# A change to a kernel

A Trainium2 kernel in Tile. Each change is traced through the code before it is run; then its result is given, and at the end why.

## The inputs

The reference program's inputs, by name, type and shape:

~~~text
x: float32 [4, 256, 56, 56]
L0_conv_w1: float32 [32, 256]
L0_conv_b1: float32 [32]
L0_conv_w2: float32 [32, 256]
L0_conv_b2: float32 [32]
L0_conv_w3: float32 [256, 256]
L0_conv_b3: float32 [256]
L0_conv_wp: float32 [2, 2]
L0_conv_bp: float32 [2]
L0_conv_bn1_g: float32 [34]
L0_conv_bn1_b: float32 [34]
L0_conv_bn1_m: float32 [34]
L0_conv_bn1_v: float32 [34]
L0_conv_cw1: float32 [32, 34]
L0_conv_bn2_g: float32 [32]
L0_conv_bn2_b: float32 [32]
L0_conv_bn2_m: float32 [32]
L0_conv_bn2_v: float32 [32]
L0_conv_cw2: float32 [32, 32]
L0_conv_cb2: float32 [32]
L1_attn_qkv_w: float32 [768, 256]
L1_attn_qkv_b: float32 [768]
L1_attn_proj_w: float32 [256, 256]
L1_attn_proj_b: float32 [256]
L1_ffn_attention_mask: float32 [8, 1, 1, 4096]
L1_ffn_wr: float32 [256, 1]
L1_ffn_br: float32 [1]
L1_ffn_w1: float32 [256, 1024]
L1_ffn_b1: float32 [1024]
L1_ffn_w2: float32 [1024, 256]
L1_ffn_b2: float32 [256]
~~~

## The kernel

This version passes the check below. Parts that the changes do not touch are left out, as marked.

~~~python
from contextlib import ExitStack
import concourse.bass as bass
import concourse.tile as tile
from concourse import mybir
from concourse._compat import with_exitstack
F32 = mybir.dt.float32
BF16 = mybir.dt.bfloat16
F32R = mybir.dt.float32r
AF = mybir.ActivationFunctionType
ALU = mybir.AluOpType
AX = mybir.AxisListType
PSUM = bass.MemoryType.PSUM
DRAM = bass.MemoryType.DRAM
P = 128
NB = 4
C = 256
H = W = 56
HW = H * W
KS = 7
PAD = 3
KK = KS * KS
WP = W + 2 * PAD
REL = 32
SH = 8
BN_EPS = GN_EPS = 1e-5
LN_EPS = 1e-5
NH = 8
DH = 32
SCALE = DH**-0.5
CSHIFT = 5.0
FF = 4 * C
TOPK = int(0.5 * HW) - 1
CH = 8 * W
NCH = HW // CH
NT = (HW + P - 1) // P
UR = 4
UF = UR * W
NU = H // UR
NR = KS + 6
POOL_ROUNDS = (2, 5, 8, 11)
COLS = (
# ... lines 42 to 47 left out
COL = {name: i for i, name in enumerate(COLS)}
def view(t, offset, dims):
    return bass.AP(t.tensor, t.offset + offset, [list(t.ap[0])] + [list(d) for d in dims])
def bn_affine(nc, pool, par, n, eps, tag):
    s = pool.tile([n, 1], F32, tag=f"{tag}s", name=f"{tag}s")
    nc.scalar.activation(s, par[:, 3:4], AF.Sqrt, bias=eps)
    nc.vector.reciprocal(s, s)
    nc.vector.tensor_tensor(s, s, par[:, 0:1], ALU.mult)
    t = pool.tile([n, 1], F32, tag=f"{tag}t", name=f"{tag}t")
    nc.vector.tensor_tensor(t, s, par[:, 2:3], ALU.mult)
    nc.vector.tensor_tensor(t, par[:, 1:2], t, ALU.subtract)
    return s, t
def split(nc, h, l, x):
    nc.vector.tensor_copy(h, x)
    nc.gpsimd.tensor_tensor(l, x, h.bitcast(F32), ALU.subtract)
@with_exitstack
def conv_layer(ctx: ExitStack, tc: tile.TileContext, d, xs: bass.AP):
    nc = tc.nc
    x = d["x"]
    const = ctx.enter_context(tc.tile_pool(name="conv_const", bufs=1))
    dram = ctx.enter_context(tc.tile_pool(name="conv_dram", bufs=1, space=DRAM))
    RW = SH * WP
    x3d = [dram.tile([WP, REL, RW], F32, name=f"x3d{n}") for n in range(NB)]
    a1d = [dram.tile([REL, HW], F32, name=f"a1d{n}") for n in range(NB)]
    a2d = [dram.tile([REL, WP * WP], F32, name=f"a2d{n}") for n in range(NB)]
    phl = dram.tile([2, 2, KS, KS, HW], F32, name="phl")
    posd = dram.tile([4, 4, 2, NR, HW], F32, name="posd")
    par = const.tile([P, len(COLS)], F32, name="par")
    nc.sync.dma_start(par, d["par"])
    gavg = const.tile([P, P], F32, name="gavg")
    nc.scalar.dma_start(gavg, d["gavg"])
    w12 = const.tile([P, 2, 2 * REL], F32, name="w12")
    nc.scalar.dma_start(w12, d["w12T"].rearrange("(c p) o -> p c o", p=P))
    w3 = const.tile([P, 2, C], F32, name="w3")
    nc.scalar.dma_start(w3, d["w3T"].rearrange("(c p) o -> p c o", p=P))
    cw1 = const.tile([P, P], F32, name="cw1")
    cw2 = const.tile([P, P], F32, name="cw2")
    stk = const.tile([P, 2, REL], F32, name="stk")
    eps = const.tile([P, 1], F32, name="eps")
    nc.vector.memset(eps, GN_EPS)
    cw1p = const.tile([P, P], F32R, name="cw1p")
    col = lambda name: par[:, COL[name] : COL[name] + 1]
    xp = ctx.enter_context(tc.tile_pool(name="x", bufs=3))
    sp = ctx.enter_context(tc.tile_pool(name="pre_small", bufs=2))
    stp = ctx.enter_context(tc.tile_pool(name="stag", bufs=2))
    mm = ctx.enter_context(tc.tile_pool(name="mm", bufs=2, space=PSUM))
    accp = ctx.enter_context(tc.tile_pool(name="acc", bufs=1, space=PSUM))
    def edges(rows):
        for i in range(PAD):
            for to, of in ((i, 2 * PAD - i), (WP - 1 - i, WP - 1 - 2 * PAD + i)):
                nc.gpsimd.tensor_copy(rows[..., to : to + 1], rows[..., of : of + 1])
    def padded_rows(q):
        yield PAD + 8 * q, 0, 8
        if q == 0:
            for i in range(PAD):
                yield i, PAD - i, 1
        if q == NCH - 1:
            for i in range(PAD):
                yield WP - 1 - i, 7 - PAD + i, 1
    s1, t1 = bn_affine(nc, const, par[:, 0:4], P, eps, "bn1")
    s2, t2 = bn_affine(nc, const, par[:, 4:8], P, eps, "bn2")
    sh = const.tile([P, 1], F32, name="sh")
    nc.vector.tensor_tensor(sh, s1, col("b12"), ALU.mult)
    nc.vector.tensor_tensor(sh[:REL], sh[:REL], t1[:REL], ALU.add)
    def load_x(n, q, at):
        t = xp.tile([P, 2, CH], F32, tag="x", name=f"x{at}{n}_{q}")
        nc.sync.dma_start(
            t, x[n, :, q * CH : (q + 1) * CH].rearrange("(c p) f -> p c f", p=P)
        )
        return t
    def prelude(n):
        st = sp.tile([P, 2, NCH, 6], F32, tag="st", name=f"st{n}")
        for q in range(NCH):
            t = load_x(n, q, "s")
            for c in range(2):
                nc.vector.bn_stats(st[:, c, q], t[:, c])
            yield
        mv = sp.tile([P, 2, 2], F32, tag="mv", name=f"mv{n}")
        for c in range(2):
            nc.vector.bn_aggr(mv[:, c], st[:, c].rearrange("p q s -> p (q s)"))
        pm = mm.tile([P, CH], F32, tag="p2", name=f"pm{n}")
        nc.tensor.matmul(pm[:, 0:2], gavg, mv[:, :, 0], start=True, stop=True)
        gm = sp.tile([P, 2], F32, tag="gm", name=f"gm{n}")
        nc.vector.tensor_copy(gm, pm[:, 0:2])
        dv = sp.tile([P, 2], F32, tag="dv", name=f"dv{n}")
# ... lines 133 to 135 left out
        pv = mm.tile([P, CH], F32, tag="p2", name=f"pv{n}")
        nc.tensor.matmul(pv[:, 0:2], gavg, dv, start=True, stop=True)
        rs = sp.tile([P, 2], F32, tag="rs", name=f"rs{n}")
# ... lines 139 to 141 left out
        for q in range(NCH):
# ... lines 143 to 149 left out
            pt = mm.tile([P, CH], F32, tag="p2", name=f"px{n}_{q}")
            for c in range(2):
                nc.tensor.matmul(pt[: 2 * REL], w12[:, c], xn[:, c], start=c == 0, stop=c == 1)
            sa = stp.tile([2 * REL, 8, WP], F32, tag="sa", name=f"sa{n}_{q}")
# ... lines 154 to 161 left out
            for to, of, k in padded_rows(q):
                nc.sync.dma_start(
                    a2d[n][:, to * WP : (to + k) * WP],
                    sa[REL:, of : of + k].rearrange("l h w -> l (h w)"),
                )
            for g in range(2):
                yield
                pt = mm.tile([P, CH], F32, tag="p2", name=f"p3_{n}_{q}_{g}")
                for c in range(2):
# ... lines 171 to 173 left out
                stag = stp.tile([P, 8, WP], F32, tag="stag", name=f"stag{n}_{q}_{g}")
# ... lines 175 to 179 left out
                for to, of, k in padded_rows(q):
                    nc.sync.dma_start(
                        x3d[n][to : to + k, g * REL // 2 : (g + 1) * REL // 2]
                        .rearrange("r l (s w) -> (l s) r w", w=WP),
                        stag[:, of : of + k],
                    )
            yield
    with ExitStack() as pre:
        pp = pre.enter_context(tc.tile_pool(name="pos", bufs=1))
        n2 = 2 * KK
        pposs = pp.tile([n2, 7], F32, name="pposs")
        nc.scalar.dma_start(pposs, d["par_pos"])
        tap = pp.tile([n2, 2, W], F32, name="tap")
        nc.scalar.dma_start(tap, d["tap"])
        mid = pp.tile([n2, 2, W], F32, name="mid")
        nc.scalar.dma_start(mid, d["mid"].to_broadcast([n2, 2, W]))
        wpos = pp.tile([P, P], F32, name="wpos")
        nc.scalar.dma_start(wpos, d["cw1_pos"])
        part = pp.tile([P, 2], F32, name="part")
        nc.scalar.dma_start(part, d["part"])
        nc.scalar.dma_start(cw1, d["cw1_diag"])
        nc.scalar.dma_start(cw2, d["cw2_diag"])
        nc.scalar.dma_start(stk, d["stack"])
        first = prelude(0)
        for _ in range(NCH):
            next(first)
        pos2 = []
        for i, loc in enumerate((mid, tap)):
            nc.vector.tensor_scalar(
                loc[:, 0], loc[:, 0], pposs[:, 4:5], pposs[:, 6:7], ALU.mult, ALU.add
            )
            nc.vector.tensor_scalar(loc[:, 1], loc[:, 1], pposs[:, 5:6], None, ALU.mult)
            t = pp.tile([n2, H, W], F32, name=f"pos2_{i}")
            nc.vector.tensor_tensor(
                t, view(loc, 0, [[0, H], [1, W]]), view(loc, W, [[1, H], [0, W]]), ALU.add
            )
            pos2.append(t)
        cen = pos2[0]
        sp1, tp1 = bn_affine(nc, const, pposs, n2, eps[:n2], "bnp")
        nc.vector.tensor_tensor(cen, cen, pos2[1], ALU.subtract)
        nc.scalar.activation(cen, cen, AF.Relu, bias=tp1, scale=sp1)
        ph = pp.tile([n2, HW], F32R, name="ph")
        pl = pp.tile([n2, HW], F32R, name="pl")
        cenf = cen.rearrange("p h w -> p (h w)")
        nc.vector.tensor_copy(ph, cenf)
        nc.vector.tensor_tensor(pl, cenf, ph.bitcast(F32), ALU.subtract)
        for i, t in enumerate((ph, pl)):
            nc.sync.dma_start(phl[i].rearrange("j a b f -> (j a b) f"), t.bitcast(F32))
        for j in range(2):
            for t in range(4):
                eng = nc.sync if t % 2 else nc.scalar
                src = phl[t % 2, j]
                eng.dma_start(posd[t, :, j, :KS], src[:, :4].rearrange("a b f -> b a f"))
                for i in range(2):
                    eng.dma_start(
                        posd[t, :, j, KS + 3 * i : KS + 3 * i + 3], src[3 * i : 3 * i + 4, 4:]
                    )
        wh = pp.tile([P, P], F32R, name="wh")
        wl = pp.tile([P, P], F32R, name="wl")
        split(nc, wh, wl, wpos)
        wt = pp.tile([P, P], F32, name="wt")
        nc.vector.tensor_scalar(wt, wh.bitcast(F32), part[:, 0:1], None, ALU.mult)
        nc.vector.scalar_tensor_tensor(
            cw1p, wl.bitcast(F32), part[:, 1:2], wt, ALU.mult, ALU.add
        )
    winp = ctx.enter_context(tc.tile_pool(name="window", bufs=2))
    yp = ctx.enter_context(tc.tile_pool(name="y", bufs=2))
    lp = ctx.enter_context(tc.tile_pool(name="logits", bufs=2))
    prp = ctx.enter_context(tc.tile_pool(name="prod", bufs=2))
    smp = ctx.enter_context(tc.tile_pool(name="soft", bufs=2))
    x_nat = x.rearrange("n (l s) f -> n l s f", s=SH)
    xs_nat = xs.rearrange("n (l s) f -> n l s f", s=SH)
    NH_, NV = UR + KS - 1, UR + PAD
    def relation(n, u):
        at = f"{n}_{u}"
        r0 = u * UR
        f = slice(u * UF, (u + 1) * UF)
        a1 = winp.tile([P, UF], F32, tag="a1", name=f"a1_{at}")
        nc.sync.dma_start(a1, a1d[n][:, f].unsqueeze(0).to_broadcast([4, REL, UF]))
        a2 = []
        for rows, step in ((NH_, 1), (NV, WP)):
            t = winp.tile([P, rows * WP], F32, tag=f"a2_{step}", name=f"a2_{step}_{at}")
            src = a2d[n]
            m = rows * WP - PAD
            o = PAD if step > 1 else 0
            nc.sync.dma_start(
                t[:, o : o + m],
                bass.AP(
                    src.tensor, src.offset + r0 * WP + o, [[step, 4], [WP * WP, REL], [1, m]]
                ),
            )
            a2.append(t)
        pos = winp.tile([P, 4, UF], F32R, tag="pos", name=f"pos_{at}")
        for i in range(0, NR, 4):
            k = min(4, NR - i)
            nc.sync.dma_start(
                pos[i // 4 * REL : (i // 4 + 1) * REL, :k].bitcast(F32),
                posd[:, :, :, i : i + k, f].rearrange("t g j r f -> (t g j) r f"),
            )
        y1 = yp.tile([P, NR, UF], F32, tag="y1", name=f"y1_{at}")
        for k0, k, t, o, step in (
            (0, KS, 0, 0, WP), (KS, 3, 1, 4, 1), (KS + 3, 3, 1, 3 * WP + 4, 1),
        ):
            nc.gpsimd.tensor_tensor(
                y1[:, k0 : k0 + k].rearrange("p k (h w) -> p k h w", w=W),
                view(a1, 0, [[0, k], [W, UR], [1, W]]),
                view(a2[t], o, [[step, k], [WP, UR], [1, W]]),
                ALU.subtract,
            )
        for k in (slice(0, KS), slice(KS, NR)):
            nc.scalar.activation(y1[:, k], y1[:, k], AF.Relu)
        return y1, pos
    def values(n, u):
        at = f"{n}_{u}"
        r0 = u * UR
        x3h = winp.tile([P, NH_, RW], F32, tag="x3h", name=f"x3h_{at}")
        x3v = winp.tile([P, NV, RW], F32, tag="x3v", name=f"x3v_{at}")
        for g in range(4):
            p = slice(g * REL, (g + 1) * REL)
            nc.sync.dma_start(
                x3h[p, :, : RW - g], x3d[n][r0 : r0 + NH_, :, g:].rearrange("r l f -> l r f")
            )
            nc.sync.dma_start(
                x3v[p], x3d[n][r0 + g : r0 + g + NV].rearrange("r l f -> l r f")
            )
        xr = smp.tile([P, SH, W], F32, tag="xr", name=f"xr_{at}")
        for c in range(UR):
            nc.sync.dma_start(
                xr[c * REL : (c + 1) * REL], x_nat[n, :, :, (r0 + c) * W : (r0 + c + 1) * W]
            )
        return x3h, x3v, xr
    def logits(n, u, y1, pos, out):
        at = f"{n}_{u}"
        lg = lp.tile([P, NR, UF], F32, tag="lg", name=f"lg_{at}")
        y1f, lgf = y1.rearrange("p k f -> p (k f)"), lg.rearrange("p k f -> p (k f)")
        chunks = [(i, min(2, NR - i)) for i in range(0, NR, 2)]
        def hidden(i, k):
            m = k * UF
            p1 = mm.tile([P, CH], F32, tag="p1", name=f"p1_{at}_{i}")
            nc.tensor.matmul(
                p1[:, :m], cw1, y1f[:, i * UF : i * UF + m], start=True, stop=False
            )
            r = slice(i // 4 * REL, (i // 4 + 1) * REL)
            nc.tensor.matmul(
                p1[:, :m], cw1p[r], pos[r, i % 4 : i % 4 + k].rearrange("p k f -> p (k f)"),
                start=False, stop=True,
            )
            y2 = yp.tile([P, CH], F32, tag="y2", name=f"y2_{at}_{i}")
            nc.scalar.activation(y2[:, :m], p1[:, :m], AF.Relu, bias=t2, scale=s2)
            return y2
        ahead = hidden(*chunks[0])
        for j, (i, k) in enumerate(chunks):
            yield
            m = k * UF
            y2, ahead = ahead, hidden(*chunks[j + 1]) if j + 1 < len(chunks) else None
            p2 = mm.tile([P, CH], F32, tag="p2", name=f"p2_{at}_{i}")
            nc.tensor.matmul(p2[:, :m], cw2, y2[:, :m], start=True, stop=True)
            nc.scalar.activation(
                lgf[:, i * UF : i * UF + m], p2[:, :m], AF.Identity, bias=col("cb2")
            )
        yield
        mx = smp.tile([P, UF], F32, tag="mx", name=f"mx_{at}")
        nc.vector.tensor_reduce(mx, lg.rearrange("p k f -> p f k"), AX.X, ALU.max)
        mxd = dram.tile([REL, 4, UF], F32, tag="mxd", name=f"mxd_{at}", bufs=3)
        nc.sync.dma_start(mxd.rearrange("l g f -> g l f"), mx)
        mg = smp.tile([P, 4, UF], F32, tag="mg", name=f"mg_{at}")
        nc.sync.dma_start(mg, mxd.unsqueeze(0).to_broadcast([4, REL, 4, UF]))
        out.extend((lg, mg))
    def sums(n, u, lg, mg, x3h, x3v, xr):
        at = f"{n}_{u}"
        r0 = u * UR
        m = smp.tile([P, UF], F32, tag="m", name=f"m_{at}", bufs=1)
        nc.vector.tensor_reduce(m, mg.rearrange("p g f -> p f g"), AX.X, ALU.max)
        lgf = lg.rearrange("p k f -> p (k f)")
        for k in (slice(0, 4), slice(4, NR)):
            nc.vector.tensor_tensor(
                lg[:, k], lg[:, k], view(m, 0, [[0, k.stop - k.start], [1, UF]]), ALU.subtract
            )
            nc.scalar.activation(lg[:, k], lg[:, k], AF.Exp)
        acc = accp.tile([P, 512], F32, tag="acc", name=f"acc_{at}")
        rs = accp.tile([P, UF], F32, tag="rs", name=f"rs_{at}")
        rp = smp.tile([P, UF], F32, tag="rp", name=f"rp_{at}", bufs=1)
        zeroed = lambda r: int(r >= KS + 3)
        ahead = {}
        for r in range(NR):
            src, o = (
                (x3h, r * RW) if r < KS
                else (x3v, (r - KS) // 3 * 3 * RW + 4 + (r - KS) % 3)
            )
            on_pool = r in POOL_ROUNDS
            if on_pool:
                e = view(lg, r * UF, [[W, UR], [0, SH], [1, W]])
            else:
                if r not in ahead:
                    k = 2 if r + 1 < NR and r + 1 not in POOL_ROUNDS else 1
                    pe = accp.tile([P, 2, UF], F32, tag="pe", name=f"pe_{at}_{r}", bufs=2)
                    nc.scalar.activation(pe[:, :k], lg[:, r : r + k], AF.Copy)
                    for i in range(k):
                        ahead[r + i] = view(pe, i * UF, [[W, UR], [0, SH], [1, W]])
                e = ahead[r]
            pr = prp.tile(
                [P, UR, SH, W], F32, tag=f"pr{int(on_pool)}", name=f"pr_{at}_{r}"
            )
            (nc.gpsimd if on_pool else nc.vector).tensor_tensor(
                pr, view(src, o, [[RW, UR], [WP, SH], [1, W]]), e, ALU.mult
            )
            for c in range(UR):
                nc.tensor.matmul(
                    acc[c * REL : (c + 1) * REL, : SH * W], stk[:, zeroed(r)],
                    pr[:, c].rearrange("p s w -> p (s w)"), start=r == 0, stop=r == NR - 1,
                )
            if r == 3:
                for k in range(NR):
                    nc.tensor.matmul(
                        rs[k % 4 * REL : (k % 4 + 1) * REL], stk[:, zeroed(k)], lg[:, k],
                        start=k < 4, stop=k + 4 >= NR,
                    )
                nc.scalar.activation(rp, rs, AF.Copy)
            yield
        rz = accp.tile([P, UF], F32, tag="rs", name=f"rz_{at}")
        for c in range(UR):
            nc.tensor.matmul(
                rz[c * REL : (c + 1) * REL, :W], stk[:, 0], rp[:, c * W : (c + 1) * W],
                start=True, stop=True,
            )
        rc = smp.tile([P, W], F32, tag="rc", name=f"rc_{at}")
        nc.vector.reciprocal(rc, rz[:, :W])
        o = smp.tile([P, SH, W], F32, tag="o", name=f"o_{at}")
        nc.vector.tensor_tensor(
            o, acc[:, : SH * W].rearrange("p (s w) -> p s w", w=W), view(rc, 0, [[0, SH], [1, W]]),
            ALU.mult,
        )
        nc.gpsimd.tensor_tensor(o, o, xr, ALU.add)
        for c in range(UR):
            nc.sync.dma_start(
                xs_nat[n, :, :, (r0 + c) * W : (r0 + c + 1) * W], o[c * REL : (c + 1) * REL]
            )
    for _ in first:
        pass
    units = [(n, u) for n in range(NB) for u in range(NU)]
    rel = {0: relation(*units[0]), 1: relation(*units[1])}
    val = {0: values(*units[0])}
    lgs = {0: []}
    for _ in logits(*units[0], *rel.pop(0), lgs[0]):
        pass
    nextp = iter(())
    for i, (n, u) in enumerate(units):
        if u == 0 and n + 1 < NB:
            nextp = prelude(n + 1)
        if i + 2 < len(units):
            rel[i + 2] = relation(*units[i + 2])
        gp = iter(())
        if i + 1 < len(units):
            val[i + 1] = values(*units[i + 1])
            lgs[i + 1] = []
            gp = logits(*units[i + 1], *rel.pop(i + 1), lgs[i + 1])
        gs = sums(n, u, *lgs.pop(i), *val.pop(i))
        for r, _ in enumerate(gs):
            next(gp, None)
            if r % 4 == 3:
                next(nextp, None)
        for _ in gp:
            pass
        if u == NU - 3:
            for _ in nextp:
                pass
def layer_norm(nc, ps, pool, mean_w, eps, src, dst, n, width, at):
    p = ps.tile([P, 2, 512], F32, tag="mm", name=f"ln_p_{at}")
    for c in range(2):
        nc.tensor.matmul(p[:, 0, :n], mean_w, src[:, c], start=c == 0, stop=c == 1)
    xc = pool.tile([P, 2, width], F32, tag="ln_xc", name=f"ln_xc_{at}")
    nc.vector.tensor_tensor(
        xc[:, :, :n], src, p[:, 0:1, :n].to_broadcast([P, 2, n]), ALU.subtract
    )
    nc.scalar.activation(dst, xc[:, :, :n], AF.Square)
    for c in range(2):
        nc.tensor.matmul(p[:, 1, :n], mean_w, dst[:, c], start=c == 0, stop=c == 1)
    rs = pool.tile([P, 1, width], F32, tag="ln_rs", name=f"ln_rs_{at}")
    nc.scalar.activation(rs[:, 0, :n], p[:, 1, :n], AF.Sqrt, bias=eps)
    nc.vector.reciprocal(rs[:, 0, :n], rs[:, 0, :n])
    nc.vector.tensor_tensor(
        dst, xc[:, :, :n], rs[:, :, :n].to_broadcast([P, 2, n]), ALU.mult
    )
@with_exitstack
def attn_layer(ctx: ExitStack, tc: tile.TileContext, d, xs: bass.AP, ts: bass.AP):
    nc = tc.nc
    const = ctx.enter_context(tc.tile_pool(name="attn_const", bufs=1))
    tp = ctx.enter_context(tc.tile_pool(name="t", bufs=1))
    lnp = ctx.enter_context(tc.tile_pool(name="attn_ln", bufs=3))
    kp = ctx.enter_context(tc.tile_pool(name="kphi", bufs=2))
    qp = ctx.enter_context(tc.tile_pool(name="q", bufs=1))
    smp = ctx.enter_context(tc.tile_pool(name="attn_small", bufs=2))
    sqp = ctx.enter_context(tc.tile_pool(name="sq", bufs=3))
    outp = ctx.enter_context(tc.tile_pool(name="attn_out", bufs=2))
    mm = ctx.enter_context(tc.tile_pool(name="attn_mm", bufs=1, space=PSUM))
    ftp = ctx.enter_context(tc.tile_pool(name="attn_ft", bufs=2, space=PSUM))
    accp = ctx.enter_context(tc.tile_pool(name="attn_acc", bufs=1, space=PSUM))
    HR = DH // 2
    par = const.tile([P, len(COLS)], F32, name="apar")
    nc.sync.dma_start(par, d["par"])
    col = lambda name: par[:, COL[name] : COL[name] + 1]
    ident = const.tile([P, P], F32, name="aident")
    nc.sync.dma_start(ident, d["ident"])
    wkv = const.tile([P, 2, 2, 2 * P], F32, name="wkv")
    nc.sync.dma_start(wkv, d["kv_wT"].rearrange("(c p) g o -> p c g o", p=P))
    wq = const.tile([P, 2, C], F32, name="wq")
    nc.sync.dma_start(wq, d["q_wT"].rearrange("(c p) o -> p c o", p=P))
    wo = const.tile([P, 2, C], F32, name="wo")
    nc.sync.dma_start(wo, d["proj_wT"].rearrange("(c p) o -> p c o", p=P))
    kvb = const.tile([P, 2, 2, P], F32, name="kvb")
    nc.sync.dma_start(kvb, d["kv_b"].to_broadcast([P, 2, 2, P]))
    nc.vector.tensor_scalar(kvb[:, :, 0], kvb[:, :, 0], SCALE, None, ALU.mult)
    eps = const.tile([P, 1], F32, name="aeps")
    nc.vector.memset(eps, LN_EPS)
    hsum = const.tile([P, DH], F32, name="hsum")
    nc.sync.dma_start(hsum, d["head_sum"])
    psel = const.tile([P, 8, P], F32R, name="psel")
    psel16 = const.tile([P, 2, P], F32R, name="psel16")
    hbc = const.tile([P, 4, P], F32R, name="hbc")
    with tc.tile_pool(name="attn_load", bufs=1) as lp:
        for i, (dst, name, n) in enumerate(
            ((psel, "pair_sum", 8), (psel16, "pair_sum16", 2), (hbc, "head_bc", 4))
        ):
            x = lp.tile([P, n, P], F32, name=f"al{i}")
            nc.sync.dma_start(x, d[name].rearrange("n p o -> p n o"))
            nc.vector.tensor_copy(dst, x)
    bd = [[const.tile([P, P], F32, name=f"bd{i}_{g}") for i in range(3)] for g in range(2)]
# ... lines 507 to 510 left out
    NF = 2 * DH + 1 + 17 * DH
    NA, NBF = DH + 1 + 8 * DH, 8 * DH + HR
    for b in range(NB):
        xn = tp.tile([P, 2, HW], F32, tag="xn", name=f"xn{b}")
        for m in range(NT):
# ... lines 516 to 518 left out
            if m % 4 == 0:
                n = min(4 * P, HW - m * P)
                t = lnp.tile([P, 2, 4 * P], F32, tag="t", name=f"t_{at}", bufs=2)
# ... lines 522 to 524 left out
            p = mm.tile([P, 2, P], F32, tag="mm", name=f"tt_{at}")
            for c in range(2):
                nc.tensor.transpose(p[:mn, c], t[:, c, m % 4 * P : m % 4 * P + mn], ident)
            st = lnp.tile([P, 6], F32, tag="st", name=f"st_{at}")
            nc.vector.bn_stats(st[:mn], p[:mn].rearrange("p c f -> p (c f)"))
            mv = lnp.tile([P, 2], F32, tag="mv", name=f"mv_{at}")
            nc.vector.bn_aggr(mv[:mn], st[:mn])
            rs = lnp.tile([P, 1], F32, tag="rs", name=f"rs_{at}")
            nc.scalar.activation(rs[:mn], mv[:mn, 1:2], AF.Sqrt, bias=eps[:mn])
            nc.vector.reciprocal(rs[:mn], rs[:mn])
            xt = lnp.tile([P, 2, P], F32, tag="xt", name=f"xt_{at}")
# ... lines 536 to 538 left out
            p = mm.tile([P, 2, P], F32, tag="mm", name=f"tx_{at}")
# ... lines 540 to 542 left out
        oT = tp.tile([P, 2, HW], F32, tag="oT", name=f"oT{b}")
        for g in range(2):
            bg = f"{b}_{g}"
            acc = accp.tile([P, 2, 512], F32, tag="T", name=f"T_{bg}")
            GO = 512 - DH - 1
            for m in range(NT):
# ... lines 549 to 551 left out
                p = mm.tile([P, 2, P], F32, tag="mm", name=f"kv_{at}")
# ... lines 553 to 557 left out
                phi = kp.tile([P, 4, NF], F32, tag="phi", name=f"phi_{at}")
                v = kp.tile([P, P], F32, tag="v", name=f"v_{at}")
# ... lines 560 to 587 left out
            lo = smp.tile([P, 2 * DH], F32, tag="lo", name=f"lo_{bg}")
# ... lines 589 to 591 left out
            cv = smp.tile([P, 1], F32, tag="cv", name=f"cv_{bg}")
            nc.scalar.activation(cv, acc[:, 0, DH : DH + 1], AF.Copy, scale=CSHIFT * CSHIFT)
            sk = smp.tile([P, 1], F32, tag="sk", name=f"sk_{bg}")
# ... lines 595 to 598 left out
            td = smp.tile([P, 2, 8, 2, DH], F32, tag="td", name=f"td_{bg}", bufs=1)
# ... lines 600 to 604 left out
            tc_ = smp.tile([P, 16, DH], F32, tag="tc", name=f"tc_{bg}", bufs=1)
# ... lines 606 to 611 left out
            r1 = smp.tile([P, 2, DH], F32, tag="r1", name=f"r1_{bg}")
# ... lines 613 to 625 left out
            p = mm.tile([P, 4, P], F32, tag="mm", name=f"tm_{bg}")
            for j in range(4):
                nc.tensor.transpose(p[:, j], tcf[:, j * P : (j + 1) * P], ident)
            mt = smp.tile([P, 4, P], F32, tag="mt", name=f"mt_{bg}")
            nc.scalar.activation(mt, p, AF.Copy)
            p = mm.tile([P, P], F32, tag="mm", name=f"tl_{bg}")
# ... lines 632 to 636 left out
            qf = qp.tile([P, HW], F32, tag="qf", name=f"qf_{bg}")
            qa = [qp.tile([P, HW], F32R, tag=f"qa{i}", name=f"qa{i}_{bg}") for i in range(2)]
            rd = smp.tile([P, 2, CH], F32, tag="rd", name=f"rd_{bg}", bufs=1)
            for q in range(NCH):
                f = slice(q * CH, (q + 1) * CH)
                at = f"{bg}_{q}"
                p = mm.tile([P, CH], F32, tag="mm", name=f"pq_{at}")
# ... lines 644 to 648 left out
                qh = outp.tile([P, CH], F32R, tag="qh", name=f"qh_{at}")
                ql = outp.tile([P, CH], F32R, tag="ql", name=f"ql_{at}")
# ... lines 651 to 655 left out
                p = mm.tile([P, CH], F32, tag="mm", name=f"py_{at}")
                nc.tensor.matmul(p, bd[g][2], qf[:, f], start=True, stop=True)
                yq = outp.tile([P, CH], F32, tag="yq", name=f"yq_{at}")
                nc.vector.scalar_tensor_tensor(yq, p, sk, qf[:, f], ALU.add, ALU.mult)
                if q % 4 == 0:
                    n = min(4, NCH - q) * DH
                    pd = mm.tile([P, CH], F32, tag="num", name=f"pd_{at}")
# ... lines 663 to 668 left out
            rh = smp.tile([P, 2, CH], F32R, tag="rh", name=f"rh_{bg}", bufs=1)
            rl = smp.tile([P, 2, CH], F32R, tag="rl", name=f"rl_{bg}", bufs=1)
# ... lines 671 to 674 left out
            def squares(q, j):
# ... lines 676 to 678 left out
                for i in range(2):
                    p = ftp.tile([P, 2, 512], F32, tag="ft", name=f"ft_{at}_{i}")
                    s = sqp.tile([P, 2, CH], F32, tag="sq", name=f"sq_{at}_{i}", bufs=4)
# ... lines 682 to 688 left out
                if j == 3:
                    p = ftp.tile([P, 2, 512], F32, tag="ft", name=f"f16_{at}")
# ... lines 691 to 694 left out
                    s16 = sqp.tile([P, CH], F32, tag="s16", name=f"s16_{at}", bufs=2)
# ... lines 696 to 699 left out
            for i_step, (q, j) in enumerate(steps):
# ... lines 701 to 705 left out
                if j == 0:
                    num = mm.tile([P, CH], F32, tag="num", name=f"num_{at}")
# ... lines 708 to 716 left out
                pr = mm.tile([P, CH], F32, tag="mm", name=f"pr_{at}")
# ... lines 718 to 722 left out
                rb = outp.tile([P, CH], F32, tag="rb", name=f"rb_{at}")
                nc.scalar.activation(rb, pr, AF.Copy)
                nc.vector.scalar_tensor_tensor(oT[:, g, f], num, cv, rb, ALU.add, ALU.mult)
        for q in range(NCH):
            f = slice(q * CH, (q + 1) * CH)
            t = lnp.tile([P, 2, 4 * P], F32, tag="t", name=f"tr{b}_{q}", bufs=2)
# ... lines 729 to 731 left out
            y = outp.tile([P, 2, CH], F32, tag="y", name=f"y_{b}_{q}")
            for c in range(2):
                p = mm.tile([P, CH], F32, tag="mm", name=f"po_{b}_{q}_{c}")
# ... lines 735 to 744 left out
def ffn_layer(ctx: ExitStack, tc: tile.TileContext, d, ts: bass.AP, out: bass.AP):
    nc = tc.nc
    const = ctx.enter_context(tc.tile_pool(name="ffn_const", bufs=1))
    tp = ctx.enter_context(tc.tile_pool(name="ft", bufs=2))
    up = ctx.enter_context(tc.tile_pool(name="u", bufs=2))
    rp = ctx.enter_context(tc.tile_pool(name="rank", bufs=2))
    lnp = ctx.enter_context(tc.tile_pool(name="ffn_ln", bufs=2))
    hp = ctx.enter_context(tc.tile_pool(name="h", bufs=2))
    cp = ctx.enter_context(tc.tile_pool(name="cmp", bufs=4))
    mm = ctx.enter_context(tc.tile_pool(name="ffn_mm", bufs=2, space=PSUM))
    ps1 = ctx.enter_context(tc.tile_pool(name="ffn_ps1", bufs=2, space=PSUM))
    ps2 = ctx.enter_context(tc.tile_pool(name="ffn_ps2", bufs=1, space=PSUM))
    par = const.tile([P, len(COLS)], F32, name="fpar")
    nc.sync.dma_start(par, d["par"])
    col = lambda name: par[:, COL[name] : COL[name] + 1]
    w1 = const.tile([P, 2, FF], F32, name="fw1")
    nc.sync.dma_start(w1, d["ffn_w1"].rearrange("(c p) o -> p c o", p=P))
    w2 = const.tile([P, FF // P, C], F32, name="fw2")
    nc.sync.dma_start(w2, d["ffn_w2"].rearrange("(c p) o -> p c o", p=P))
    ident = const.tile([P, P], F32, name="fident")
    nc.sync.dma_start(ident, d["ident"])
    later = const.tile([P, P], F32, name="later")
    nc.sync.dma_start(later, d["later"])
    mean_w = const.tile([P, P], F32, name="fmean")
    nc.vector.memset(mean_w, 1.0 / C)
    eps = const.tile([P, 1], F32, name="feps")
    nc.vector.memset(eps, LN_EPS)
    ones = const.tile([P, P], BF16, name="ones")
    nc.vector.memset(ones, 1.0)
    wr = const.tile([P, 2, P], F32, name="wr")
# ... lines 775 to 777 left out
    for b in range(NB):
        t = tp.tile([P, 2, HW], F32, tag="t", name=f"ft{b}")
        u = up.tile([P, 2, HW], F32, tag="u", name=f"u{b}")
        wrow = rp.tile([P, HW], F32, tag="wrow", name=f"wrow{b}")
# ... lines 782 to 784 left out
        for q in range(NCH):
# ... lines 786 to 788 left out
            p = ps1.tile([P, 512], F32, tag="ps1", name=f"pw_{at}")
# ... lines 790 to 793 left out
        wcol = rp.tile([P, NT], F32, tag="wcol", name=f"wcol{b}")
        for m in range(0, full, 8):
            e = min(full, m + 8)
            diag = rp.tile([P, 8, P], F32, tag="diag", name=f"diag{b}_{m}", bufs=1)
# ... lines 798 to 802 left out
        if full < NT:
            n = HW - full * P
            last = rp.tile([P, 8, P], F32, tag="diag", name=f"last{b}", bufs=1)
# ... lines 806 to 809 left out
        for q in range(NCH):
            f0, f1 = q * CH, (q + 1) * CH
            at = f"{b}_{q}"
            pr = ps1.tile([P, 512], F32, tag="ps1", name=f"pr_{at}")
            for m in range(NT):
                m0 = m * P
                mn = min(P, HW - m0)
                before = cp.tile([P, CH], BF16, tag="cmp", name=f"cmp_{at}_{m}")
# ... lines 818 to 827 left out
                if a < z:
                    eq = cp.tile([P, P], BF16, tag="eq", name=f"eq_{at}_{m}")
# ... lines 830 to 840 left out
            mw = cp.tile([P, CH], F32, tag="mw", name=f"mw_{at}", bufs=2)
# ... lines 842 to 844 left out
            h = hp.tile([P, FF // P, CH], F32, tag="h", name=f"h_{at}")
            for k in range(0, FF // P, 2):
                p = mm.tile([P, 2, 512], F32, tag="mm", name=f"ph_{at}_{k}")
# ... lines 848 to 856 left out
            p = ps2.tile([P, 2, 512], F32, tag="ps2", name=f"py_{at}")
            y = hp.tile([P, 2, CH], F32, tag="y", name=f"fy_{at}")
# ... lines 859 to 869 left out
def tile_hybrid(tc: tile.TileContext, d, out: bass.AP):
    with tc.tile_pool(name="scratch", bufs=1, space=DRAM) as dram:
        xs = dram.tile([NB, C, HW], F32, name="xs")
        ts = dram.tile([NB, C, HW], F32, name="ts")
        conv_layer(tc, d, xs)
        attn_layer(tc, d, xs, ts)
        ffn_layer(tc, d, ts, out)
def layouts(inputs):
# ... lines 878 to 880 left out
    rep = lambda a: np.tile(a, NB)
# ... lines 882 to 885 left out
    cols["b12"] = np.tile(np.concatenate([c("b1"), c("b2")]), 2)
    cols["cb2"] = rep(c("cb2"))
    def halves(name, a, n=2):
        for i in range(n):
            cols[f"{name}_{i}"] = a[i * P : (i + 1) * P]
# ... lines 891 to 896 left out
    cols["br"] = np.tile(f("L1_ffn_br"), P)
    halves("wr", f("L1_ffn_wr")[:, 0])
    def diag(w):
        out = np.zeros((P, P), np.float32)
        for n in range(NB):
            out[n * REL : (n + 1) * REL, n * REL : (n + 1) * REL] = w.T
        return out
    def reflected(n):
        lin = np.linspace(-1.0, 1.0, n, dtype=np.float32)
        return np.pad(lin, PAD, mode="reflect")
# ... lines 907 to 917 left out
    )
    def pair_sums():
        s = np.zeros((2, 4, 2, 2, DH, 4, DH), np.float32)
        for e in range(2):
            for r in range(DH // 2):
                for a in range(DH):
                    s[e, r // 4, :, e, a, r % 4, a] = 1
                    s[e, r // 4, :, e, (a + r) % DH, r % 4, a] = 1
        return s.reshape(8, P, P)
    def pair_sums16():
        s = np.zeros((2, 2, 2, DH, 2, 2, DH), np.float32)
        for t in range(2):
            for e in range(2):
                for a in range(DH):
                    s[t, :, e, a, t, e, a] = 1
                    s[t, :, e, (a + DH // 2) % DH, t, e, a] = 1
        return s.reshape(2, P, P)
    g = np.arange(P) // (C // 32)
    cw1 = c("cw1")
    return {
        "x": f("x").reshape(NB, C, HW),
        "par": np.stack([cols[k] for k in COLS], axis=1),
        "par_pos": np.repeat(
            np.concatenate(
                [np.stack([c(f"bn1_{k}")[REL:] for k in "gbmv"], axis=1), c("wp"), c("bp")[:, None]],
                axis=1,
            ),
            KK, axis=0,
        ),
        "tap": np.tile(
            np.stack(
                [
                    np.stack([reflected(W)[kj : kj + W], reflected(H)[ki : ki + H]])
                    for ki in range(KS) for kj in range(KS)
                ]
            ),
            (2, 1, 1),
        ),
        "mid": np.stack([reflected(W)[PAD:-PAD], reflected(H)[PAD:-PAD]])[None],
        "ident": np.eye(P, dtype=np.float32),
        "gavg": (g[:, None] == g[None, :]).astype(np.float32) / np.float32(C // 32),
        "later": (np.arange(P)[None, :] > np.arange(P)[:, None]).astype(np.float32),
        "w12T": np.concatenate([c("w1"), c("w2")]).T,
        "w3T": c("w3").T,
        "cw1_diag": diag(cw1[:, :REL]),
        "cw1_pos": np.tile(cw1_pos.reshape(REL, P), (4, 1)),
        "part": np.stack([i % REL < 16, i % REL >= 16], axis=1).astype(np.float32),
        "stack": stack.reshape(P, 2, REL),
        "cw2_diag": diag(c("cw2")),
# ... lines 967 to 977 left out
def kernel(**inputs):
    import numpy as np
    import concourse.bacc as bacc
    from concourse.bass_utils import run_bass_kernel_spmd
    nc = bacc.Bacc("TRN2", target_bir_lowering=False, num_devices=1)
    arrays, d = {}, {}
    for name, a in layouts(inputs).items():
        a = np.ascontiguousarray(a)
        arrays[f"in_{name}"] = a
        d[name] = nc.dram_tensor(
            f"in_{name}", a.shape, mybir.dt.from_np(a.dtype), kind="ExternalInput"
        ).ap()
    out = nc.dram_tensor("out", (NB, C, HW), F32, kind="ExternalOutput").ap()
    with tile.TileContext(nc) as tc:
# ... lines 992 to 995 left out
~~~

## The check

Each version is built for the chip and then run in the instruction-level simulator with its race detector on. The run must end, and the outputs must be finite and agree with the reference within bounds. A version can fail by a data race, a semaphore race, a deadlock, NaN or inf, wrong values, a read of memory that it has not written, or a refusal by the build. The simulator fills memory that was never written with NaN and refuses most reads of bytes that still belong to an earlier tile. Tile gives a tile its slot at its first write; tiles of one tag take their slots in the order in which the code first writes them, while other ready work may be reordered; a deadlock over slots is found when the kernel is built.

## Change 1, to the kernel above

~~~diff
--- before.py
+++ after.py
@@ -37,7 +37,8 @@
 UF = UR * W
 NU = H // UR
 NR = KS + 6
-POOL_ROUNDS = (2, 5, 8, 11)
+POOL_ROUNDS = (2, 5, 8, 12)
+ROUNDS = (0, 1, 2, 3, 4, 6, 7, 5, 9, 8, 10, 11, 12)
 COLS = (
     [f"bn1_{k}" for k in "gbmv"]
     + [f"bn2_{k}" for k in "gbmv"]
@@ -83,6 +84,7 @@
     cw1 = const.tile([P, P], F32, name="cw1")
     cw2 = const.tile([P, P], F32, name="cw2")
     stk = const.tile([P, 2, REL], F32, name="stk")
+    rep = const.tile([REL, P], F32, name="rep")
     eps = const.tile([P, 1], F32, name="eps")
     nc.vector.memset(eps, GN_EPS)
     cw1p = const.tile([P, P], F32R, name="cw1p")
@@ -200,6 +202,7 @@
         nc.scalar.dma_start(cw1, d["cw1_diag"])
         nc.scalar.dma_start(cw2, d["cw2_diag"])
         nc.scalar.dma_start(stk, d["stack"])
+        nc.scalar.dma_start(rep, d["replicate"])
         first = prelude(0)
         for _ in range(NCH):
             next(first)
@@ -244,7 +247,7 @@
         )
     winp = ctx.enter_context(tc.tile_pool(name="window", bufs=2))
     yp = ctx.enter_context(tc.tile_pool(name="y", bufs=2))
-    lp = ctx.enter_context(tc.tile_pool(name="logits", bufs=2))
+    lp = ctx.enter_context(tc.tile_pool(name="logits", bufs=3))
     prp = ctx.enter_context(tc.tile_pool(name="prod", bufs=2))
     smp = ctx.enter_context(tc.tile_pool(name="soft", bufs=2))
     x_nat = x.rearrange("n (l s) f -> n l s f", s=SH)
@@ -276,18 +279,23 @@
                 pos[i // 4 * REL : (i // 4 + 1) * REL, :k].bitcast(F32),
                 posd[:, :, :, i : i + k, f].rearrange("t g j r f -> (t g j) r f"),
             )
-        y1 = yp.tile([P, NR, UF], F32, tag="y1", name=f"y1_{at}")
+        y1 = [
+            yp.tile([P, 8 - 3 * i, UF], F32, tag=f"y1_{i}", name=f"y1_{i}_{at}", bufs=1)
+            for i in range(2)
+        ]
         for k0, k, t, o, step in (
-            (0, KS, 0, 0, WP), (KS, 3, 1, 4, 1), (KS + 3, 3, 1, 3 * WP + 4, 1),
+            (0, KS, 0, 0, WP), (KS, 1, 1, 4, 1), (KS + 1, 2, 1, 5, 1),
+            (KS + 3, 3, 1, 3 * WP + 4, 1),
         ):
+            y = y1[k0 // 8][:, k0 % 8 : k0 % 8 + k]
             nc.gpsimd.tensor_tensor(
-                y1[:, k0 : k0 + k].rearrange("p k (h w) -> p k h w", w=W),
+                y.rearrange("p k (h w) -> p k h w", w=W),
                 view(a1, 0, [[0, k], [W, UR], [1, W]]),
                 view(a2[t], o, [[step, k], [WP, UR], [1, W]]),
                 ALU.subtract,
             )
-        for k in (slice(0, KS), slice(KS, NR)):
-            nc.scalar.activation(y1[:, k], y1[:, k], AF.Relu)
+        nc.scalar.activation(y1[0], y1[0], AF.Relu)
+        nc.scalar.activation(y1[1], y1[1], AF.Relu)
         return y1, pos
     def values(n, u):
         at = f"{n}_{u}"
@@ -311,13 +319,14 @@
     def logits(n, u, y1, pos, out):
         at = f"{n}_{u}"
         lg = lp.tile([P, NR, UF], F32, tag="lg", name=f"lg_{at}")
-        y1f, lgf = y1.rearrange("p k f -> p (k f)"), lg.rearrange("p k f -> p (k f)")
+        lgf = lg.rearrange("p k f -> p (k f)")
         chunks = [(i, min(2, NR - i)) for i in range(0, NR, 2)]
         def hidden(i, k):
             m = k * UF
             p1 = mm.tile([P, CH], F32, tag="p1", name=f"p1_{at}_{i}")
             nc.tensor.matmul(
-                p1[:, :m], cw1, y1f[:, i * UF : i * UF + m], start=True, stop=False
+                p1[:, :m], cw1, y1[i // 8][:, i % 8 : i % 8 + k].rearrange("p k f -> p (k f)"),
+                start=True, stop=False,
             )
             r = slice(i // 4 * REL, (i // 4 + 1) * REL)
             nc.tensor.matmul(
@@ -338,30 +347,31 @@
                 lgf[:, i * UF : i * UF + m], p2[:, :m], AF.Identity, bias=col("cb2")
             )
         yield
-        mx = smp.tile([P, UF], F32, tag="mx", name=f"mx_{at}")
+        out.append(lg)
+    def largest(n, u, lg):
+        at = f"{n}_{u}"
+        mx = smp.tile([P, UF], F32, tag="mx", name=f"mx_{at}", bufs=1)
         nc.vector.tensor_reduce(mx, lg.rearrange("p k f -> p f k"), AX.X, ALU.max)
-        mxd = dram.tile([REL, 4, UF], F32, tag="mxd", name=f"mxd_{at}", bufs=3)
-        nc.sync.dma_start(mxd.rearrange("l g f -> g l f"), mx)
-        mg = smp.tile([P, 4, UF], F32, tag="mg", name=f"mg_{at}")
-        nc.sync.dma_start(mg, mxd.unsqueeze(0).to_broadcast([4, REL, 4, UF]))
-        out.extend((lg, mg))
-    def sums(n, u, lg, mg, x3h, x3v, xr):
-        at = f"{n}_{u}"
-        r0 = u * UR
-        m = smp.tile([P, UF], F32, tag="m", name=f"m_{at}", bufs=1)
-        nc.vector.tensor_reduce(m, mg.rearrange("p g f -> p f g"), AX.X, ALU.max)
-        lgf = lg.rearrange("p k f -> p (k f)")
+        for i, k in enumerate((2 * REL, REL)):
+            t = smp.tile([2 * REL, UF], F32, tag=f"mt{i}", name=f"mt{i}_{at}", bufs=1)
+            nc.scalar.activation(t[:k], mx[k : 2 * k], AF.Copy)
+            yield
+            nc.vector.tensor_tensor(mx[:k], mx[:k], t[:k], ALU.max)
+        m = mm.tile([P, UF], F32, tag="p2", name=f"m_{at}")
+        nc.tensor.matmul(m, rep, mx[:REL], start=True, stop=True)
+        yield
         for k in (slice(0, 4), slice(4, NR)):
             nc.vector.tensor_tensor(
                 lg[:, k], lg[:, k], view(m, 0, [[0, k.stop - k.start], [1, UF]]), ALU.subtract
             )
             nc.scalar.activation(lg[:, k], lg[:, k], AF.Exp)
+    def sums(n, u, lg, x3h, x3v, xr):
+        at = f"{n}_{u}"
+        r0 = u * UR
         acc = accp.tile([P, 512], F32, tag="acc", name=f"acc_{at}")
-        rs = accp.tile([P, UF], F32, tag="rs", name=f"rs_{at}")
-        rp = smp.tile([P, UF], F32, tag="rp", name=f"rp_{at}", bufs=1)
         zeroed = lambda r: int(r >= KS + 3)
         ahead = {}
-        for r in range(NR):
+        for i, r in enumerate(ROUNDS):
             src, o = (
                 (x3h, r * RW) if r < KS
                 else (x3v, (r - KS) // 3 * 3 * RW + 4 + (r - KS) % 3)
@@ -374,11 +384,12 @@
                     k = 2 if r + 1 < NR and r + 1 not in POOL_ROUNDS else 1
                     pe = accp.tile([P, 2, UF], F32, tag="pe", name=f"pe_{at}_{r}", bufs=2)
                     nc.scalar.activation(pe[:, :k], lg[:, r : r + k], AF.Copy)
-                    for i in range(k):
-                        ahead[r + i] = view(pe, i * UF, [[W, UR], [0, SH], [1, W]])
+                    for j in range(k):
+                        ahead[r + j] = view(pe, j * UF, [[W, UR], [0, SH], [1, W]])
                 e = ahead[r]
             pr = prp.tile(
-                [P, UR, SH, W], F32, tag=f"pr{int(on_pool)}", name=f"pr_{at}_{r}"
+                [P, UR, SH, W], F32, tag=f"pr{int(on_pool)}", name=f"pr_{at}_{r}",
+                bufs=2 if on_pool else 3,
             )
             (nc.gpsimd if on_pool else nc.vector).tensor_tensor(
                 pr, view(src, o, [[RW, UR], [WP, SH], [1, W]]), e, ALU.mult
@@ -386,24 +397,11 @@
             for c in range(UR):
                 nc.tensor.matmul(
                     acc[c * REL : (c + 1) * REL, : SH * W], stk[:, zeroed(r)],
-                    pr[:, c].rearrange("p s w -> p (s w)"), start=r == 0, stop=r == NR - 1,
-                )
-            if r == 3:
-                for k in range(NR):
-                    nc.tensor.matmul(
-                        rs[k % 4 * REL : (k % 4 + 1) * REL], stk[:, zeroed(k)], lg[:, k],
-                        start=k < 4, stop=k + 4 >= NR,
-                    )
-                nc.scalar.activation(rp, rs, AF.Copy)
+                    pr[:, c].rearrange("p s w -> p (s w)"), start=i == 0, stop=i == NR - 1,
+                )
             yield
-        rz = accp.tile([P, UF], F32, tag="rs", name=f"rz_{at}")
-        for c in range(UR):
-            nc.tensor.matmul(
-                rz[c * REL : (c + 1) * REL, :W], stk[:, 0], rp[:, c * W : (c + 1) * W],
-                start=True, stop=True,
-            )
         rc = smp.tile([P, W], F32, tag="rc", name=f"rc_{at}")
-        nc.vector.reciprocal(rc, rz[:, :W])
+        nc.vector.reciprocal(rc, weight_sums[n, u])
         o = smp.tile([P, SH, W], F32, tag="o", name=f"o_{at}")
         nc.vector.tensor_tensor(
             o, acc[:, : SH * W].rearrange("p (s w) -> p s w", w=W), view(rc, 0, [[0, SH], [1, W]]),
@@ -414,32 +412,84 @@
             nc.sync.dma_start(
                 xs_nat[n, :, :, (r0 + c) * W : (r0 + c + 1) * W], o[c * REL : (c + 1) * REL]
             )
+    weight_sums = {}
+    def weights_sum(n, u, lg):
+        at = f"{n}_{u}"
+        lgf = lg.rearrange("p k f -> p (k f)")
+        rs = accp.tile([P, CH], F32, tag="rs", name=f"rs_{at}")
+        for i in range(0, NR, 2):
+            j = i // 2 % 4
+            k = min(2, NR - i) * UF
+            nc.tensor.matmul(
+                rs[j * REL : (j + 1) * REL, :k], stk[:, int(i >= KS + 3)],
+                lgf[:, i * UF : i * UF + k], start=i < 8, stop=i + 8 >= NR,
+            )
+        rp = smp.tile([P, 2, UF], F32, tag="rp", name=f"rp_{at}", bufs=1)
+        nc.scalar.activation(rp.rearrange("p k f -> p (k f)"), rs, AF.Copy)
+        yield
+        rz = accp.tile([P, W], F32, tag="rs", name=f"rz_{at}")
+        for k in range(2):
+            for c in range(UR):
+                nc.tensor.matmul(
+                    rz[c * REL : (c + 1) * REL], stk[:, 0], rp[:, k, c * W : (c + 1) * W],
+                    start=k == 0, stop=k == 1,
+                )
+        weight_sums[n, u] = rz
     for _ in first:
         pass
     units = [(n, u) for n in range(NB) for u in range(NU)]
-    rel = {0: relation(*units[0]), 1: relation(*units[1])}
-    val = {0: values(*units[0])}
-    lgs = {0: []}
-    for _ in logits(*units[0], *rel.pop(0), lgs[0]):
+    count = len(units)
+    rel, val, lgs, gps = {}, {}, {}, {}
+    def start_logits(i):
+        lgs[i] = []
+        gps[i] = logits(*units[i], *rel.pop(i), lgs[i])
+    def step(g):
+        if g is not None:
+            next(g, None)
+    for i in range(2):
+        rel[i] = relation(*units[i])
+    val[0] = values(*units[0])
+    start_logits(0)
+    for _ in gps.pop(0):
         pass
+    for _ in largest(*units[0], lgs[0][0]):
+        pass
+    start_logits(1)
+    for _ in range(3):
+        step(gps[1])
     nextp = iter(())
     for i, (n, u) in enumerate(units):
         if u == 0 and n + 1 < NB:
             nextp = prelude(n + 1)
-        if i + 2 < len(units):
-            rel[i + 2] = relation(*units[i + 2])
-        gp = iter(())
-        if i + 1 < len(units):
-            val[i + 1] = values(*units[i + 1])
-            lgs[i + 1] = []
-            gp = logits(*units[i + 1], *rel.pop(i + 1), lgs[i + 1])
-        gs = sums(n, u, *lgs.pop(i), *val.pop(i))
-        for r, _ in enumerate(gs):
-            next(gp, None)
-            if r % 4 == 3:
-                next(nextp, None)
-        for _ in gp:
-            pass
+        gs = sums(n, u, lgs[i][0], *val.pop(i))
+        ws = weights_sum(n, u, lgs[i][0])
+        gm = None
+        for slot in range(NR):
+            step(gs)
+            if slot == 2:
+                if i + 2 < count:
+                    rel[i + 2] = relation(*units[i + 2])
+                if i + 1 < count:
+                    val[i + 1] = values(*units[i + 1])
+            if slot < 6:
+                step(gps.get(i + 1))
+            if slot == 5 and i + 1 < count:
+                gps.pop(i + 1)
+            if slot == 6 and i + 1 < count:
+                gm = largest(*units[i + 1], lgs[i + 1][0])
+                step(gm)
+            if slot in (8, 9, 10, 11):
+                step(gm)
+            if slot == 8 and i + 2 < count:
+                start_logits(i + 2)
+            if slot in (8, 10, 12):
+                step(gps.get(i + 2))
+            if slot in (6, 8):
+                step(ws)
+            if slot in (4, 7, 9, 11):
+                step(nextp)
+        del lgs[i]
+        step(gs)
         if u == NU - 3:
             for _ in nextp:
                 pass
@@ -963,6 +1013,7 @@
         "cw1_pos": np.tile(cw1_pos.reshape(REL, P), (4, 1)),
         "part": np.stack([i % REL < 16, i % REL >= 16], axis=1).astype(np.float32),
         "stack": stack.reshape(P, 2, REL),
+        "replicate": np.tile(np.eye(REL, dtype=np.float32), (1, 4)),
         "cw2_diag": diag(c("cw2")),
         "kv_b": np.stack([kvb[s, g] for g in range(2) for s in (0, 1)]).reshape(1, 2, 2, P),
         "kv_wT": kvw.transpose(3, 1, 0, 2).reshape(C, 2, 2 * P),
@@ -988,7 +1039,7 @@
             f"in_{name}", a.shape, mybir.dt.from_np(a.dtype), kind="ExternalInput"
         ).ap()
     out = nc.dram_tensor("out", (NB, C, HW), F32, kind="ExternalOutput").ap()
-    with tile.TileContext(nc) as tc:
+    with tile.TileContext(nc, schedule_with_timeline_sim=True) as tc:
         tile_hybrid(tc, d, out)
     r = run_bass_kernel_spmd(nc, [arrays], core_ids=[0])
     return r.results[0]["out"].reshape(NB, C, H, W)
~~~

### Trace

1. Hunks in order.
 - `POOL_ROUNDS` becomes (2, 5, 8, 12), and `ROUNDS` reorders the 13 rounds.
 - A const tile `rep` [32, 128] is added and loaded from `d["replicate"]`.
 - `lp` goes to bufs=3.
 - `y1` splits into `y1_0` (8 rows) and `y1_1` (5 rows), bufs=1 each, and `hidden` indexes them.
 - The DRAM round trip `mxd`/`mg`/`m` is replaced by `largest`, with SBUF `mx`, `mt0`, `mt1` and `m` in PSUM tag `p2`.
 - `sums` iterates `ROUNDS`, and tag `pr0` gets 3 buffers.
 - The weight sums move to `weights_sum` (`rs`, `rp`, `rz`).
 - The driver loop is rewritten over 13 slots.
 - `layouts` gains `replicate`, and the context gains `schedule_with_timeline_sim=True`.

2. `y1` fill. The entries give k0=0,k=7 into `y1[0][:, 0:7]`; k0=7,k=1 into `y1[0][:, 7:8]` with o=4; k0=8,k=2 into `y1[1][:, 0:2]` with o=5; k0=10,k=3 into `y1[1][:, 2:5]`. The old triple for 7..9 used o=4 with step 1, so entry 8 had offset 5: the same. Chunks are i=0,2,..,12: i=6 reads `y1[0][:, 6:8]`, i=8 reads `y1[1][:, 0:2]`, i=12 reads `y1[1][:, 4:5]`. No chunk straddles the split, and every row is written and passed through Relu.

3. Does bufs=1 on `y1_0`/`y1_1` deadlock? At the start `relation(0)` and `relation(1)` are both traced before `logits(0)`. The first write of `y1_0(1)` must wait for the release of `y1_0(0)`, whose readers are the `hidden` matmuls traced later. Those need `pos(0)` (2 slots), `p1`, `y2`, `p2` and `lg(0)`; none needs anything from unit 1. The blocked Pool subtract and the Relu behind it are not ready, and other ready work may pass them. If the order were strictly the written one, the Relu of unit 1 would stand before the `y2` activations of unit 0 and there would be a cycle; slots are assigned at first write and ready work moves ahead, so that order is not imposed.

4. The steady state of the same question. Generator steps: #1 runs hidden0, #2 hidden1 plus logits chunk 0, and so on; #7 runs hidden6, #8 the last chunk, #9 the append. Steps 1..3 of unit i+2 fall at slots 8, 10, 12, and steps 4..9 at slots 0..5 of the next trip. At slot 2 `relation` runs before step #6, so hidden0..hidden4 are already traced, while hidden5 and hidden6 still read `y1_1`. The next `y1_1` write waits for these two only; they need p1 slots freed by the activations of hidden3 and hidden4. No edge leads back to the new relation.

5. Does `lgs[i + 1][0]` exist at slot 6? 3 + 6 = 9 steps, and #9 executes `out.append(lg)` at slot 5, so it does. For unit 1 the three initial `step(gps[1])` calls supply steps 1..3. At i=count-2, `start_logits` is skipped and `gps.get(count)` is None. At i=count-1, `gm` stays None. `rel[i+2]` is made at slot 2 and popped at slot 8.

6. `largest`: slot 6 reduces into `mx` and copies partitions 64..127 to `t[:64]`. Slot 8 takes the max of 64 partitions and copies 32..63. Slot 9 takes the max of 32 and runs the matmul. Slot 10 subtracts and applies Exp. ACT moves partitions from starts 64 and 32 to start 0, at quadrant starts. Both DVE inputs start at partition 0, so the Trainium skill's rule in "VectorE: DVE Perf Modes" on inputs in different quadrants is kept. Tile orders the in-place `mx` writes against the ACT reads. The two halves folded, all four groups reach `mx[:32]`.

7. `m`: lhsT `rep` [32, 128] is `np.tile(np.eye(32), (1, 4))`, rhs `mx[:32]` is [32, 224], the result [128, 224] with m[32g+l]=mx[l]. That is 896 bytes, one bank. The subtract has one SBUF and one PSUM input, as the Trainium skill's "PSUM — Partial Sum Buffer" requires at most one from PSUM. Any rounding of the replicated max is equal in all four groups and cancels between numerator and denominator. `rep` is loaded once before use.

8. Do the `p2` slots close a ring? `m(i+1)` at slot 9 is freed by the two subtracts, which need `lg(i+1)`, complete since slot 5. `logits(i+2)` takes `p2` at slots 10 and 12, later in order. The printed part of the prelude holds no `p2` tile over a yield. PSUM total: p1 2, p2 2, acc 1, rs 1, pe 2 = 8 banks, as before.

9. `sums`: the order is 0,1,2,3,4,6,7,5,9,8,10,11,12. `pe` pairs: (0,1), (3,4), (6,7), (9,10), and 11 alone since 12 is a Pool round. All 13 rounds occur once. pe(9) is alive until round 10 and pe(11) takes the other slot. `start=i == 0` hits each quadrant's first matmul and `zeroed(r)` still goes by r. The inner index is now `j`, so `i` is not overwritten.

10. `weights_sum`: i=0,2,4,6 start quadrants 0..3 with 448 columns; i=8,10 accumulate into 0,1; i=12 into quadrant 2, columns 0..223. Columns 224..447 of quadrant 2 keep the i=4 result, so the whole of `rs` is written before the copy. The last matmul, which has the stop flag, writes only half those columns; the Trainium skill says `last_mm` has no observable effect on hardware. Zeroed rows are i=10 (10, 11) and i=12: equal to r>=10. `rz` adds both halves k and all four groups, giving the same total of 49 terms.

11. Timing of `rs`/`rz` in one bank: the `rp` copy releases `rs`, `rz` follows at slot 8, and the reciprocal comes in the 14th step of `gs`. The next `rs` is at slot 6 of the next trip. `weight_sums[n, u]` is set at slot 8, before that read. `lg(i)` received Exp in the previous trip, unit 0 before the loop.

12. `lg` lifetimes: i, i+1, and i+2 from slot 10; three buffers. x3h and x3v of i+1 use the second buffers while i is read. The prelude gets 4 steps per unit and is drained at u=11, before `relation` for the next image at u=12.

13. SBUF in bytes per partition: window 84928, y 11648+3584, logits 34944, prod 35840, soft 12096, x 10752, stag 7936, const about 5800, small about 960: about 208500 of about 212,800. The change adds 512 + 7168 - 6272 = 1408, with y1 against lg at zero. The part of `prelude` left out may hold another tile, so the total cannot be closed; a failure would need 4.3 to 5.7 KB hidden there.

14. Removed block: `mxd` and its DMA waits go together with their only readers.

15. Weighing: indices, slots, flags and lifetimes close. The riskiest new access is the `y1_1` write ahead of its predecessor's readers in one buffer. It closes because `hidden` of unit i+1 depends on nothing of unit i+2. Left over are the near-full SBUF and that order. A pass is expected.

Verdict before the run: it passes the check (chance of passing: 80 in 100).

### Result

The version passed the check.

## Why change 1 passed

A near version was refused by the build:

~~~text
ValueError: Not enough space for pool "soft" with 11.8125 kb per partition, max_allocated=0 in MemoryType.SB. There was 4.71875 kb per partition left
  Pool allocated at kernel.py:252
  line 1037, in kernel: tile_hybrid(tc, d, out)
  line 918, in tile_hybrid: conv_layer(tc, d, xs)
~~~

From that version to this one:

~~~diff
--- before.py
+++ after.py
@@ -280,16 +280,21 @@
                 posd[:, :, :, i : i + k, f].rearrange("t g j r f -> (t g j) r f"),
             )
-        y1 = yp.tile([P, NR, UF], F32, tag="y1", name=f"y1_{at}")
+        y1 = [
+            yp.tile([P, 8 - 3 * i, UF], F32, tag=f"y1_{i}", name=f"y1_{i}_{at}", bufs=1)
+            for i in range(2)
+        ]
         for k0, k, t, o, step in (
-            (0, KS, 0, 0, WP), (KS, 3, 1, 4, 1), (KS + 3, 3, 1, 3 * WP + 4, 1),
+            (0, KS, 0, 0, WP), (KS, 1, 1, 4, 1), (KS + 1, 2, 1, 5, 1),
+            (KS + 3, 3, 1, 3 * WP + 4, 1),
         ):
+            y = y1[k0 // 8][:, k0 % 8 : k0 % 8 + k]
             nc.gpsimd.tensor_tensor(
-                y1[:, k0 : k0 + k].rearrange("p k (h w) -> p k h w", w=W),
+                y.rearrange("p k (h w) -> p k h w", w=W),
                 view(a1, 0, [[0, k], [W, UR], [1, W]]),
                 view(a2[t], o, [[step, k], [WP, UR], [1, W]]),
                 ALU.subtract,
             )
-        for k in (slice(0, KS), slice(KS, NR)):
-            nc.scalar.activation(y1[:, k], y1[:, k], AF.Relu)
+        nc.scalar.activation(y1[0], y1[0], AF.Relu)
+        nc.scalar.activation(y1[1], y1[1], AF.Relu)
         return y1, pos
     def values(n, u):
@@ -315,5 +320,5 @@
         at = f"{n}_{u}"
         lg = lp.tile([P, NR, UF], F32, tag="lg", name=f"lg_{at}")
-        y1f, lgf = y1.rearrange("p k f -> p (k f)"), lg.rearrange("p k f -> p (k f)")
+        lgf = lg.rearrange("p k f -> p (k f)")
         chunks = [(i, min(2, NR - i)) for i in range(0, NR, 2)]
         def hidden(i, k):
@@ -321,5 +326,6 @@
             p1 = mm.tile([P, CH], F32, tag="p1", name=f"p1_{at}_{i}")
             nc.tensor.matmul(
-                p1[:, :m], cw1, y1f[:, i * UF : i * UF + m], start=True, stop=False
+                p1[:, :m], cw1, y1[i // 8][:, i % 8 : i % 8 + k].rearrange("p k f -> p (k f)"),
+                start=True, stop=False,
             )
             r = slice(i // 4 * REL, (i // 4 + 1) * REL)
@@ -1034,5 +1040,5 @@
         ).ap()
     out = nc.dram_tensor("out", (NB, C, HW), F32, kind="ExternalOutput").ap()
-    with tile.TileContext(nc) as tc:
+    with tile.TileContext(nc, schedule_with_timeline_sim=True) as tc:
         tile_hybrid(tc, d, out)
     r = run_bass_kernel_spmd(nc, [arrays], core_ids=[0])
~~~

The tightest place is SBUF. The near version already had `lp` at three buffers and `pr0` at three, but kept `y1` as one tile [P, 13, 224] of float32: 11648 bytes in each of two buffers, 23296 in all. The message says pool "soft" needs 11.8125 KB (12096 bytes) with 4.71875 KB (4832 bytes) left, a shortage of 7264 bytes.

In this version `yp.tile([P, 8 - 3 * i, UF], ..., bufs=1)` makes tiles of 7168 and 4480 bytes, one buffer each. That returns 11648 bytes: 16480 are left for 12096, so 4384 stay free. The figures needed and left come from the message, the sizes from the code.

The saving gives up the second buffer, so the split must fit the readers. Chunks of two begin at 0, 2, ..., 12 and row 8 is a boundary. The loop fills row 7 alone (offset 4) and rows 8 to 9 from offset 5, as before. `relation(1)` is traced before `logits(0)`, yet nothing in unit 0 needs unit 1. By the stated Tile rule, other ready work may pass the `nc.gpsimd.tensor_tensor` subtract that waits for the slot, and the Relu behind it. The build, which also sets `schedule_with_timeline_sim=True`, found no deadlock; that line changes no tile size, and no run shown separates its effect on the order from the split. Behaviour on a chip was not run.

The trace in hindsight. The forecast was right. Steps 3 and 4 decided it, with step 13 for space. False in step 4: "The next `y1_1` write waits for these two only". The matmul of hidden4 (i=8) reads `y1[1][:, 0:2]` too, so there are three readers; being traced does not mean completed. The conclusion stands. Step 13 left its total open because part of `prelude` is left out; the message settles it, with 4384 bytes free. Of its other sums, soft 12096 and the net change of 1408 recount correctly. Step 10's "49 terms" rests on the unprinted `stack` contents, and step 8 speaks only for the printed prelude. The result settles the slot-order doubt for the build. It does not test PSUM accumulation on silicon.

To carry over. When a change adds buffers and pays for them by splitting a tile into single-buffered parts, add up the pools in bytes, check that no reader's chunk crosses the split, and check that the old tile's readers depend on nothing behind the new tile's first write.
